# Rescheduling of the first two attention units' score maxima around the expert phase, with double-buffered down-projection PSUM

A Trainium2 kernel in raw Bass, reviewed for correctness before it was run.

## The reference

~~~python
import numpy as np
import jax
import jax.numpy as jnp
def _softmax(x, axis=-1):
    return jax.nn.softmax(x, axis=axis)
def _gelu(x):
    return jax.nn.gelu(x, approximate=True)
def _silu(x):
    return jax.nn.silu(x)
def _sigmoid(x):
    return jax.nn.sigmoid(x)
def _layernorm(x, axis=-1, eps=1e-05):
    m = jnp.mean(x, axis=axis, keepdims=True)
    v = jnp.var(x, axis=axis, keepdims=True)
    return (x - m) / jnp.sqrt(v + eps)
def _scatter_add(tgt, idx, src, axis=0):
    return tgt.at[idx].add(src)
def _segment_sum(src, seg, n):
    return jax.ops.segment_sum(src, seg, n)
kernel_name = 'mk_prb_d1_jaxref_r4_bb6ff9'
def setup_inputs(seed: int=0):
    np.random.seed(seed)
    _w = jnp.asarray
    def _L0_attn_setup():
        import jax, jax.numpy as jnp
        import numpy as np
        EMBED_DIM = 256
        NUM_HEADS = 16
        HEAD_DIM = EMBED_DIM // NUM_HEADS
        R = 8
        ALPHA = 32
        SCALING = ALPHA / R
        def _lora_linear(x, W, b, A, Bm):
            return x @ W.T + b + SCALING * (x @ A.T @ Bm.T)
        key = jax.random.key(seed)
        ks = jax.random.split(key, 12)
        d = EMBED_DIM
        s = 1.0 / np.sqrt(d)
        inp = {'x': jax.random.normal(ks[0], (4, 512, d), dtype=jnp.float32), 'Wq': jax.random.normal(ks[1], (d, d), dtype=jnp.float32) * s, 'bq': jax.random.normal(ks[2], (d,), dtype=jnp.float32) * s, 'Wk': jax.random.normal(ks[3], (d, d), dtype=jnp.float32) * s, 'bk': jax.random.normal(ks[4], (d,), dtype=jnp.float32) * s, 'Wv': jax.random.normal(ks[5], (d, d), dtype=jnp.float32) * s, 'bv': jax.random.normal(ks[6], (d,), dtype=jnp.float32) * s, 'Wo': jax.random.normal(ks[7], (d, d), dtype=jnp.float32) * s, 'bo': jax.random.normal(ks[8], (d,), dtype=jnp.float32) * s, 'Aq': jax.random.normal(ks[9], (R, d), dtype=jnp.float32) * s, 'Bq': jnp.zeros((d, R), dtype=jnp.float32), 'Av': jax.random.normal(ks[10], (R, d), dtype=jnp.float32) * s, 'Bv': jnp.zeros((d, R), dtype=jnp.float32)}
        return inp
    _L0_attn_in = _L0_attn_setup()
    def _L0_ffn_setup():
        import jax, jax.numpy as jnp
        import numpy as np
        EMBED = 256
        NUM_EXPERTS = 8
        TOP_K = 2
        key = jax.random.key(seed)
        ks = jax.random.split(key, 6)
        scale = EMBED ** (-0.5)
        return {'x': jax.random.normal(ks[0], (4, 1024, EMBED), jnp.float32), 'router_w': jax.random.normal(ks[1], (EMBED, NUM_EXPERTS), jnp.float32) * scale, 'router_b': jnp.zeros((NUM_EXPERTS,), jnp.float32), 'we_gate': jax.random.normal(ks[2], (NUM_EXPERTS, EMBED, EMBED), jnp.float32) * scale, 'we_up': jax.random.normal(ks[3], (NUM_EXPERTS, EMBED, EMBED), jnp.float32) * scale, 'we_down': jax.random.normal(ks[4], (NUM_EXPERTS, EMBED, EMBED), jnp.float32) * scale}
    _L0_ffn_in = _L0_ffn_setup()
    _d = {'L0_attn_x': _L0_attn_in['x'], 'L0_attn_Wq': _L0_attn_in['Wq'], 'L0_attn_bq': _L0_attn_in['bq'], 'L0_attn_Wk': _L0_attn_in['Wk'], 'L0_attn_bk': _L0_attn_in['bk'], 'L0_attn_Wv': _L0_attn_in['Wv'], 'L0_attn_bv': _L0_attn_in['bv'], 'L0_attn_Wo': _L0_attn_in['Wo'], 'L0_attn_bo': _L0_attn_in['bo'], 'L0_attn_Aq': _L0_attn_in['Aq'], 'L0_attn_Bq': _L0_attn_in['Bq'], 'L0_attn_Av': _L0_attn_in['Av'], 'L0_attn_Bv': _L0_attn_in['Bv'], 'L0_ffn_router_w': _L0_ffn_in['router_w'], 'L0_ffn_router_b': _L0_ffn_in['router_b'], 'L0_ffn_we_gate': _L0_ffn_in['we_gate'], 'L0_ffn_we_up': _L0_ffn_in['we_up'], 'L0_ffn_we_down': _L0_ffn_in['we_down']}
    _x0 = _d['L0_attn_x']
    _d['L0_attn_x'] = jax.random.normal(jax.random.fold_in(jax.random.key(seed), 1), (8, 512, 256), dtype=_x0.dtype)
    del _x0
    return _d
def reference(L0_attn_x, L0_attn_Wq, L0_attn_bq, L0_attn_Wk, L0_attn_bk, L0_attn_Wv, L0_attn_bv, L0_attn_Wo, L0_attn_bo, L0_attn_Aq, L0_attn_Bq, L0_attn_Av, L0_attn_Bv, L0_ffn_router_w, L0_ffn_router_b, L0_ffn_we_gate, L0_ffn_we_up, L0_ffn_we_down):
    def _L0_attn_ref(x, Wq, bq, Wk, bk, Wv, bv, Wo, bo, Aq, Bq, Av, Bv):
        import jax, jax.numpy as jnp
        import numpy as np
        EMBED_DIM = 256
        NUM_HEADS = 16
        HEAD_DIM = EMBED_DIM // NUM_HEADS
        R = 8
        ALPHA = 32
        SCALING = ALPHA / R
        def _lora_linear(x, W, b, A, Bm):
            return x @ W.T + b + SCALING * (x @ A.T @ Bm.T)
        B, T, C = x.shape
        H, D = (NUM_HEADS, HEAD_DIM)
        q = _lora_linear(x, Wq, bq, Aq, Bq)
        k = x @ Wk.T + bk
        v = _lora_linear(x, Wv, bv, Av, Bv)
        q = q.reshape(B, T, H, D).transpose(0, 2, 1, 3)
        k = k.reshape(B, T, H, D).transpose(0, 2, 1, 3)
        v = v.reshape(B, T, H, D).transpose(0, 2, 1, 3)
        scores = jnp.einsum('bhqd,bhkd->bhqk', q, k) / np.sqrt(D).astype(np.float32)
        weights = jax.nn.softmax(scores, axis=-1)
        out = jnp.einsum('bhqk,bhkd->bhqd', weights, v)
        out = out.transpose(0, 2, 1, 3).reshape(B, T, C)
        return out @ Wo.T + bo
    def _L0_ffn_ref(x, router_w, router_b, we_gate, we_up, we_down):
        import jax, jax.numpy as jnp
        import numpy as np
        EMBED = 256
        NUM_EXPERTS = 8
        TOP_K = 2
        x_shape = x.shape
        x_flat = x.reshape(-1, x_shape[-1])
        num_tokens = x_flat.shape[0]
        router_logits = x_flat @ router_w + router_b
        topk_weights, topk_indices = jax.lax.top_k(router_logits, k=TOP_K)
        topk_weights = jax.nn.softmax(topk_weights, axis=-1)
        token_idx_mesh = jnp.repeat(jnp.arange(num_tokens), TOP_K)
        expert_idx_mesh = topk_indices.reshape(-1)
        sort_permutation = jnp.argsort(expert_idx_mesh)
        sorted_expert_idx = expert_idx_mesh[sort_permutation]
        sorted_token_idx = token_idx_mesh[sort_permutation]
        group_sizes = jnp.bincount(sorted_expert_idx, length=NUM_EXPERTS)
        sorted_tokens = x_flat[sorted_token_idx]
        ff_gate = jax.lax.ragged_dot(sorted_tokens, we_gate, group_sizes)
        ff_up = jax.lax.ragged_dot(sorted_tokens, we_up, group_sizes)
        activated = jax.nn.silu(ff_gate) * ff_up
        ff_out = jax.lax.ragged_dot(activated, we_down, group_sizes)
        sorted_weights = topk_weights.reshape(-1)[sort_permutation]
        ff_out = ff_out * sorted_weights[:, None]
        output_flat = jnp.zeros_like(x_flat).at[sorted_token_idx].add(ff_out)
        return output_flat.reshape(x_shape)
    x = L0_attn_x
    xn = _layernorm(x, axis=-1)
    x = x + _L0_attn_ref(xn, L0_attn_Wq, L0_attn_bq, L0_attn_Wk, L0_attn_bk, L0_attn_Wv, L0_attn_bv, L0_attn_Wo, L0_attn_bo, L0_attn_Aq, L0_attn_Bq, L0_attn_Av, L0_attn_Bv) + _L0_ffn_ref(xn, L0_ffn_router_w, L0_ffn_router_b, L0_ffn_we_gate, L0_ffn_we_up, L0_ffn_we_down)
    return x
_drawn_inputs = setup_inputs
def setup_inputs(seed=0):
    import zlib
    import numpy as np
    out = dict(_drawn_inputs(seed))
    spreads = {'L0_attn_Bq': (0.0, 0.1), 'L0_attn_Bv': (0.0, 0.1), 'L0_ffn_router_b': (0.0, 0.1)}
    factors = {'L0_attn_bq': 4.854, 'L0_attn_bk': 8.0}
    for name, (base, spread) in spreads.items():
        noise = np.random.default_rng([zlib.crc32(name.encode()), seed]).standard_normal(out[name].shape)
        drawn = base * np.exp(spread * noise) if base else spread * noise
        out[name] = jnp.asarray(drawn.astype(out[name].dtype))
    for name, factor in factors.items():
        out[name] = (out[name] * factor).astype(out[name].dtype)
    return out
~~~

## The kernel before

This version passed the check below.

Parts that the change does not touch are left out, as marked.

~~~python
from contextlib import ExitStack
import concourse.bass as bass
from concourse import mybir
P = 128
ALU = mybir.AluOpType
ACT = mybir.ActivationFunctionType
X = mybir.AxisListType.X
F32 = mybir.dt.float32
F32R = mybir.dt.float32r
I32 = mybir.dt.int32
U32 = mybir.dt.uint32
B, T, C = 8, 512, 256
H, D, R = 16, 16, 8
E = 8
NTOK = B * T
TT = T // P
CC = C // P
G = 4
HG = H // G
UNITS = B * G
NS = HG * TT
STEPS = 2 * TT
EPS = 1e-5
LORA_SCALE = 4.0
ZROW = 96
KROWS = 98
REG_TILES = NTOK // P + 1
REG = REG_TILES * P
SLOT_TILES = 2 * NTOK // P + E
SPARE_TILES = E
ROWS = E * REG + SPARE_TILES * P
C_ID, C_TRI, C_ONE = 0, P, 2 * P
C_IOTA = 3 * P
C_BASE = C_IOTA + TT * E
C_THR = C_BASE + TT * E
C_LOW = C_THR + E * 32
C_P = C_LOW + E * E
C_PAD = C_P + 1
C_END = C_PAD + E
PLAN = {
# ... lines 41 to 44 left out
}
EPI = ["OT", "NT0", "NT1", "WO0", "WO1", "WO2", "WO3"]
LAST_BATCH = {"NT0", "NT1", "WO0", "WO1", "WO2", "WO3"}
KINDS = {"first": 0, "mid": 1, "last": B - 1}
def uses(kind, g, i):
    out = []
    for name in PLAN.get((g, i), []):
        if kind == "first" and (name in LAST_BATCH or (name == "OT" and g == 0)):
            continue
        if kind == "last" and name == "MT" and g == G - 1:
            continue
        out.append(name)
    return out
def listed(kind):
    return [(g, n) for g in range(G) for i in range(STEPS) for n in uses(kind, g, i)]
N_FIRST, N_MID, N_LAST = len(listed("first")), len(listed("mid")), len(listed("last"))
# ... lines 61 to 71 left out
def lora_attention_moe(nc, x, wqT, wkT, wvT, woT, bq, bk, bv, bo, aq, bqT, av, bvT, rw, rb, wg, wu, wd, cst, out):
    qk_scr = nc.dram_tensor("qk_scr", [2, H, 2, D, NTOK], F32).ap()
    v_scr = nc.dram_tensor("v_scr", [NTOK, C], F32).ap()
    xg_scr = nc.dram_tensor("xg_scr", [ROWS, C], F32).ap()
    yg_scr = nc.dram_tensor("yg_scr", [SLOT_TILES * P, C], F32).ap()
    tab_scr = nc.dram_tensor("tab_scr", [P, 2], I32).ap()
    ctx = ExitStack()
    with ctx:
        def sb(name, shape, dt=F32):
            return ctx.enter_context(nc.sbuf_tensor(name, shape, dt))
        def sem(name):
            return ctx.enter_context(nc.semaphore(name))
        def sems(*names):
            return [sem(n) for n in names]
        consts = sb("consts", [P, C_END])
# ... lines 87 to 142 left out
        tab_i = sb("tab_i", [P, 2], I32)
        tab_row = sb("tab_row", [1, 2 * P], I32)
        pad_f = sb("pad_f", [P, E])
        pad_i = sb("pad_i", [P, E], I32)
        zero_rows = sb("zero_rows", [P, C])
        stack = sb("stack", [P, G, 2, HG * T], F32R)
        q_now = sb("q_now", [ZROW, T], F32R)
        v_st = sb("v_st", [P, TT, C])
        v_aug = sb("v_aug", [P, G, TT, HG, 32])
        with nc.sbuf_tensor("wd_lo", [P, E, CC, C], F32R) as wd_lo:
            pass
        probs = sb("probs", [P, 2, HG * T])
        wgu_lo = stack[:, 2:4, :, :].rearrange("p g a n -> p (g a n)").rearrange("p (e k n) -> p e k n", e=E, k=CC)
        staged = v_aug[:, :, :, :, :].rearrange("p g t h d -> p (g t h d)")
# ... lines 157 to 179 left out
        s_ps = ctx.enter_context(nc.psum_tensor("s_ps", [P, 4, T], F32))
        st_ps = ctx.enter_context(nc.psum_tensor("st_ps", [P, 2, T], F32))
        o_ps = ctx.enter_context(nc.psum_tensor("o_ps", [P, T], F32))
        misc = ctx.enter_context(nc.psum_tensor("misc", [P, T], F32))
        p_ps, a_xt_ps, v_ps = s_ps[:, 0:2, :], s_ps[:, 2:4, :], st_ps
        rt_ps, rk_ps = o_ps, misc
        prep_ps = [misc, o_ps, p_ps[:, 0, :], p_ps[:, 1, :]]
        gu_ps, xt_ps, ht_ps = s_ps[:, 0:2, :], st_ps, [o_ps, misc]
        dn_ps = s_ps[:, 2, 0:C]
        early_ps = s_ps[:, 3, :]
        epi_banks = {"OT": misc, "NT0": s_ps[:, 0, :], "NT1": s_ps[:, 1, :], "WO0": s_ps[:, 2, :], "WO1": s_ps[:, 3, :],
                     "WO2": st_ps[:, 0, :], "WO3": st_ps[:, 1, :]}
        def bank_of(kind, name):
            if kind == "start":
                return early_ps
            return epi_banks[name] if kind == "epi" else misc
        w_in, staged_in, whi_done, wlo_done = sems("w_in", "staged_in", "whi_done", "wlo_done")
        settled, bvw, setup = sems("settled", "bvw", "setup")
        prep_full, prep_done = sems("prep_full", "prep_done")
        x_ld = sems("x_ld0", "x_ld1")
        ln_chain, guessed, newton_chain, rstd_done, ln_done = sems("ln_chain", "guessed", "newton_chain", "rstd_done", "ln_done")
# ... lines 201 to 204 left out
        rk_full, row_done, rank_chain, egap_done, pos_ready = sems("rk_full", "row_done", "rank_chain", "egap_done", "pos_ready")
        scattered, ct_full = sems("scattered", "ct_full")
        tab_chain, tab_ready, tab_out, tab_in, rows_ready = sems("tab_chain", "tab_ready", "tab_out", "tab_in", "rows_ready")
        halves_set, zeroed, pad_out, spare_out = sems("halves_set", "zeroed", "pad_out", "spare_out")
        xg_in = [sem(f"xg_in{s}") for s in range(4)]
        y_out = sems("y_out0", "y_out1")
        rows_in = [None] + [sem(f"rows_in{g}") for g in range(1, G)]
        ones_in, xlo_done, hlo_done = sems("ones_in", "xlo_done", "hlo_done")
        xt_full, xgT_done, gu_full, th_done, hg_chain, h_done = sems("xt_full", "xgT_done", "gu_full", "th_done", "hg_chain", "h_done")
        ht_full, hT_done, dn_full, y_done = sems("ht_full", "hT_done", "dn_full", "y_done")
        misc_full, misc_free = sems("misc_full", "misc_free")
        stack_in = [sem(f"stack_in{g}") for g in range(G)]
        max_in = [sem(f"max_in{g}") for g in range(G)]
        q_now_in = sem("q_now_in")
        s_full, max_done, st_full, exp_done = sems("s_full", "max_done", "st_full", "exp_done")
        av_done, vst_in, vaug_done, osb_ready = sems("av_done", "vst_in", "vaug_done", "osb_ready")
        mt_chain, ot_chain = sems("mt_chain", "ot_chain")
        posg_done, wg_done, yb_in, comb_chain, comb_done = sems("posg_done", "wg_done", "yb_in", "comb_chain", "comb_done")
        res_in, res_out = sems("res_in", "res_out")
        N_W = 15
        LO_SLOTS = (2, 3)
        STACK_DMAS = 5
        SETUPS = 2
        NEWTON = 3
        LN_LINKS, NEWTON_LINKS = TT + 4, 4 * NEWTON
        ROUTE_LINKS, RANK_LINKS = 10, 5
        COMB_LINKS = 3
        TABLE_LINKS = 13
        block = ctx.enter_context(nc.Block())
        def chain(eng, signal, start):
            n = [0]
            def link(ins):
                n[0] += 1
                ins.then_inc(signal, 1)
                eng.wait_ge(signal, start + n[0])
            return link, n
        def settle(eng):
            eng.sem_inc(settled, 1)
        def wait_if(eng, signal, value):
            if not isinstance(value, int) or value > 0:
                eng.wait_ge(signal, value)
        def projections(eng, body):
            body(0, 0, 3)
            with eng.Fori(0, (B - 4) // 2) as i:
                body(2 * i + 1, 1, 3)
                body(2 * i + 2, 0, 3)
            for a in range(B - 3, B):
                body(a, a % 2, min(3, B - 1 - a))
        def zero_pads(eng, experts):
            eng.wait_ge(zeroed, 1)
            eng.wait_ge(tab_ready, 1)
            rows = [eng.value_load(pad_i[0:1, e:e + 1], min_val=e * REG, max_val=e * REG + NTOK) for e in experts]
            for row in rows:
                eng.dma_start(xg_scr[bass.ds(row, P), :], zero_rows[:, :]).then_inc(pad_out, 16)
        def slot_tiles(eng, step, early=None, between=None):
            for s in (-2, -1, 0, 1):
                step(s, s // 2, s)
            for v in range(2):
                with eng.Fori(0, HG) as j:
                    for q in range(2 * TT):
                        step(8 * HG * v + 8 * j + (q + 2), 4 * HG * v + 4 * j + (q + 2) // 2, q + 2)
                        if early:
                            early(v, j, q)
                if between:
                    between(v)
            for s in range(2 * 8 * HG + 2, SLOT_TILES + 1):
                step(s, s // 2, s)
        def tiles_ahead(late, i, q):
            n = 2 * i + q
            if not late:
                return [n]
            return [2 * n - NS, 2 * n - NS + 1] if n >= NS // 2 else []
        def batches(eng, body):
            body(0, "first")
            with eng.Fori(1, B - 1) as b:
                body(b, "mid")
            body(B - 1, "last")
        def rows_of(dram, a):
            return dram[bass.ds(a * T, T), :].rearrange("(t p) c -> p t c", p=P)
        @block.sync
        def _(sp):
            def load_x(a, s):
                sp.dma_start(x_in[:, s, :, :], rows_of(x, a)).then_inc(x_ld[s], 16)
            def store_qk(a, m):
                sp.wait_ge(lo_done, 4 * a + (m + 1))
                settle(sp)
                for part, src in ((0, qk_hi), (1, qk_lo)):
                    sp.dma_start(qk_scr[m % 2, 8 * (m // 2):8 * (m // 2) + 8, part, :, bass.ds(a * T, T)],
                                 src[:, m % 2, :].bitcast(F32)).then_inc(qk_out[m % 2], 16)
            def load_stack(a, g):
                cols, hs = bass.ds(a * T, T), slice(HG * g, HG * g + HG)
                q_pair = qk_scr[0, hs, :, :, cols].rearrange("h l d n -> (l d) h n")
                k_pair = qk_scr[1, hs, :, :, cols].rearrange("h l d n -> (l d) h n")
                k_hi, k_lo = (qk_scr[1, hs, p, :, cols].rearrange("h d n -> d h n") for p in (0, 1))
                for row, j, src in ((0, 0, q_pair), (32, 0, q_pair), (0, 1, k_pair), (32, 1, k_lo), (48, 1, k_hi)):
                    dst = stack[row:row + src.shape[0], g, j, :].bitcast(F32).rearrange("p (h n) -> p h n", h=HG)
                    sp.dma_start(dst, src).then_inc(stack_in[g], 16)
            def load_max(b, g, freed):
                sp.wait_ge(misc_free, freed)
                for row, src in ((ZROW, nmax_hi), (ZROW + 1, nmax_lo)):
                    sp.dma_start(stack[row:row + 1, g, 0, :].bitcast(F32).rearrange("p (r q) -> p r q", r=NS),
# ... lines 306 to 320 left out
            def expert_weights(e):
                wait_if(sp, wlo_done, e)
                settle(sp)
                for src, dst in ((wg, staged_gu[:, :, 0:C]), (wu, staged_gu[:, :, C:2 * C]), (wd, staged_d)):
                    sp.dma_start(dst, src[bass.ds(e, 1), :, :].rearrange("e (k p) n -> p (e k) n", p=P)).then_inc(staged_in, 16)
            def fixed_rows(g, signal):
                for rows, j in ((slice(64, ZROW), slice(0, 2)), (slice(ZROW, KROWS), slice(1, 2))):
                    sp.dma_start(stack[rows, g, j, :].bitcast(F32), stack[rows, 0, j, :].bitcast(F32)).then_inc(signal, 16)
            def load_table():
                sp.wait_ge(tab_ready, 1)
# ... lines 331 to 334 left out
            def project(a, s, more):
                expert_weights(a)
                for m in range(2):
                    store_qk(a, m)
                if more == 3:
                    sp.wait_ge(ln_done, TT * a + 2 * TT)
                    settle(sp)
                    load_x(a + 3, 1 - s)
                if more == 0:
                    load_table()
                sp.wait_ge(v_copied, 2 * a + 2)
                settle(sp)
                sp.dma_start(rows_of(v_scr, a), v_out_st[:, :, :]).then_inc(v_out, 16)
                for m in range(2, 4):
                    store_qk(a, m)
            projections(sp, project)
# ... lines 351 to 360 left out
            def load_xg(s, c):
                n = sp.value_load(tab_row[0:1, bass.ds(2 * s, 1)], min_val=0, max_val=ROWS // P - 1)
                wait_if(sp, xt_full, s - 3)
                sp.dma_start(xg[:, c % 4, :], xg_t[bass.ds(n, 1), :, :].rearrange("o p c -> (o p) c")).then_inc(xg_in[c % 4], 16)
            def expert_step(s, half, c):
                if c == -2:
                    for k in range(3):
                        load_xg(k, k)
                if c + 5 < SLOT_TILES:
                    load_xg(s + 5, c + 5)
                if c == -2:
                    sp.wait_ge(v_out, 16 * B)
                    for q in range(2):
                        sp.wait_ge(qk_out[q], 64 * B)
                    sp.wait_ge(setup, SETUPS)
                    load_stack(0, 0)
                    fixed_rows(1, rows_in[1])
                    load_stack(0, 1)
                    load_v(0)
                if c == SLOT_TILES - 1:
                    sp.wait_ge(gu_full, SLOT_TILES)
                    for g in LO_SLOTS:
                        fixed_rows(g, rows_in[g])
                        load_stack(0, g)
                if c >= 1:
                    sp.wait_ge(y_done, s)
                    sp.dma_start(yg_scr[bass.ds(P * s - P, P), :], yt[:, (c - 1) % 2, :]).then_inc(y_out[(c - 1) % 2], 16)
            slot_tiles(sp, expert_step, between=lambda v: load_max(0, 0, 1) if v == 0 else None)
            def load_res(d):
                wait_if(sp, res_out, 16 * d)
                if not isinstance(d, int):
                    settle(sp)
                sp.dma_start(res, rows_of(x, d)).then_inc(res_in, 16)
            def store_out(d, freed):
                sp.wait_ge(misc_free, freed)
                if not isinstance(d, int):
                    settle(sp)
                sp.dma_start(rows_of(out, d), res).then_inc(res_out, 16)
            sp.wait_ge(dn_full, SLOT_TILES)
            for s in range(2):
                sp.wait_ge(y_out[s], 16 * (SLOT_TILES // 2))
            def attention(b, kind):
                if kind != "first":
                    sp.wait_ge(st_full, NS * G * b)
                    settle(sp)
                    load_stack(b, 3)
# ... lines 407 to 410 left out
                def next_stack(g):
                    sp.wait_ge(st_full, NS * G * b + NS * (g + 1))
                    settle(sp)
                    load_stack(b + 1, g)
# ... lines 415 to 432 left out
            for t in range(TT):
                sp.wait_ge(misc_free, misc_before(0, "epi", 0, f"WO{t}") + 1)
                sp.dma_start(out[(B - 1) * T + P * t:(B - 1) * T + P * t + P, :], res[:, t, :]).then_inc(res_out, 16)
            sp.wait_ge(res_out, 16 * (B - 1 + TT))
        @block.tensor
        def _(pe):
            pe.wait_ge(w_in, 16 * N_W)
            for k, (lo_a, lo_b) in enumerate(((aq_s, bqT_s), (av_s, bvT_s))):
                for c in range(CC):
                    last = pe.matmul(prep_ps[k][:, C * c:C * c + C], lo_a[:, P * c:P * c + P], lo_b[:, :], start=True, stop=True)
                last.then_inc(prep_full, 1)
            pe.matmul(prep_ps[2][:, 0:E], ones[0:1, :], rb_row[:, :], start=True, stop=True).then_inc(prep_full, 1)
            pe.wait_ge(bvw, 1)
            for k in range(CC):
                pe.matmul(prep_ps[3][:, 0:C], bv_wide[:, k, :], wo_s[:, k, :], start=(k == 0), stop=False)
            pe.matmul(prep_ps[3][:, 0:C], ones[0:1, :], bo_row[:, :], start=False, stop=True).then_inc(prep_full, 1)
            def transpose_x(a, s):
                pe.wait_ge(ln_done, TT * a + TT)
# ... lines 451 to 461 left out
            def project(a, s, more):
# ... lines 463 to 477 left out
                for m in range(4):
# ... lines 479 to 483 left out
                    if m == 1:
                        ranks(a)
                        if more == 0:
                            pe.wait_ge(logits_done, B)
                            pe.matmul(rt_ps[:, 0:E], ones, seen[:, :], start=True, stop=True).then_inc(ct_full, 1)
                    if m == 2 and more:
                        transpose_x(a + 1, 1 - s)
            transpose_x(0, 0)
            pe.wait_ge(prep_done, 4)
            projections(pe, project)
            def use(b, kind, g, name):
                bank = bank_of(kind, name)
                after = {"NT1": "NT0", "WO1": "WO0", "WO2": "WO0", "WO3": "WO0"}.get(name, name) if kind == "epi" else name
                wait_if(pe, misc_free, misc_before(b, kind, g, after))
                if name == "MT":
                    u1, par = (0, 0) if kind == "start" else (G * b + g + 1, (g + 1) % 2)
                    pe.wait_ge(max_done, NS * (u1 + 1))
                    last = pe.transpose(bank[0:NS, 0:P], nmax[:, par, :], ident)
                elif name == "OT":
# ... lines 503 to 514 left out
                last.then_inc(misc_full, 1)
            def score(v, g, k):
                j, t = k // TT, k % TT
                wait_if(pe, max_done, NS * v + (k - 3))
                pe.matmul(s_ps[:, k % 4, :], stack[0:ZROW, g, 0, T * j + P * t:T * j + P * t + P],
                          stack[0:ZROW, g, 1, T * j:T * j + T], start=True, stop=True).then_inc(s_full, 1)
            pe.wait_ge(row_done, B)
            pe.wait_ge(lo_done, 4 * B)
            pe.wait_ge(v_copied, 2 * B)
            pe.wait_ge(xnT_done, 2 * B)
            pe.wait_ge(wlo_done, E)
            pe.wait_ge(tab_in, 16)
            pe.wait_ge(tab_ready, 1)
            expert_reg = [pe.alloc_register(f"expert_{k}") for k in range(4)]
            def expert_of(c):
                return pe.snap(expert_reg[c % 4], min_val=0, max_val=E - 1)
            def transpose_tile(s, half, c):
                pe.wait_ge(xg_in[c % 4], tile_loads(s, c))
                wait_if(pe, xlo_done, s - 1)
                for k in range(CC):
                    last = pe.transpose(xt_ps[:, c % 2, P * k:P * k + P], xg[:, c % 4, P * k:P * k + P], ident)
# ... lines 536 to 538 left out
            def load_expert(s, c):
                pe.reg_load(expert_reg[c % 4], tab_row[0:1, bass.ds(2 * s + 1, 1)])
            def product(dst, xT, w_hi, w_lo, e, between=None):
                for k in range(CC):
                    if k == CC - 1 and between:
# ... lines 544 to 548 left out
            def gate_up(s, c):
                e = expert_of(c)
                pe.wait_ge(xlo_done, s + 1)
                wait_if(pe, h_done, s - 1)
                next_expert = (lambda: load_expert(s + 1, c + 1)) if c + 1 < SLOT_TILES else None
                product(gu_ps[:, c % 2, :], xgT[:, c % 2, :, :], wgu_hi, wgu_lo, e, next_expert).then_inc(gu_full, 1)
            def transpose_hidden(s, c):
                pe.wait_ge(h_done, s + 1)
                wait_if(pe, hlo_done, s - 1)
                for k in range(CC):
                    last = pe.transpose(ht_ps[c % 2][:, P * k:P * k + P], hid[:, c % 2, P * k:P * k + P], ident)
                last.then_inc(ht_full, 1)
            def down(s, c):
                e = expert_of(c)
                pe.wait_ge(hlo_done, s + 1)
                wait_if(pe, y_done, s)
                product(dn_ps, hidT[:, c % 2, :, :], wd_hi, wd_lo, e).then_inc(dn_full, 1)
            def expert_step(s, half, c):
                if c == 1:
                    pe.wait_ge(stack_in[0], 16 * STACK_DMAS)
                if 0 <= c + 1 < SLOT_TILES:
                    gate_up(s + 1, c + 1)
                if 0 <= c < SLOT_TILES:
                    transpose_hidden(s, c)
                if c + 3 < SLOT_TILES:
                    transpose_tile(s + 3, half, c + 3)
                if c >= 1:
                    down(s - 1, c - 1)
            load_expert(0, 0)
            transpose_tile(0, 0, 0)
            def early(v, j, q):
                t = q // 2
                if q == 0:
                    pe.wait_ge(q_now_in, j + (HG * v + 1))
                if q % 2 == 0:
                    pe.matmul(early_ps, q_now[:, P * t:P * t + P], stack[0:ZROW, v, 1, bass.ds(T * j, T)],
                              start=True, stop=True).then_inc(s_full, 1)
                else:
                    pe.wait_ge(max_done, TT * j + (NS * v + t + 1))
                    settle(pe)
            def between(v):
                if v == 0:
                    use(0, "start", 0, "MT")
                    pe.wait_ge(misc_free, 1)
                    pe.wait_ge(stack_in[1], 16 * STACK_DMAS)
                    pe.wait_ge(rows_in[1], 16 * 2)
            slot_tiles(pe, expert_step, early, between)
            def score_t(u, g, n):
                t, j = n // HG, n % HG
                wait_if(pe, exp_done, NS * u + (n - 1))
                pe.matmul(st_ps[:, n % 2, :], stack[0:KROWS, g, 1, T * j + P * t:T * j + P * t + P],
                          stack[0:KROWS, g, 0, T * j:T * j + T], start=True, stop=True).then_inc(st_full, 1)
            def attend(w, g, t, half):
                if t == 0 and half == 0:
                    pe.wait_ge(vaug_done, w + 1)
                    wait_if(pe, osb_ready, w)
                pe.wait_ge(exp_done, NS * w + HG * (t + 1))
                n = T // 2 * half
                for j in range(HG):
# ... lines 608 to 610 left out
                if half == 1:
                    last.then_inc(av_done, 1)
            pe.wait_ge(y_done, SLOT_TILES)
            pe.wait_ge(hlo_done, SLOT_TILES)
            pe.wait_ge(h_done, SLOT_TILES)
            def attention(b, kind):
                for g in range(G):
                    u = G * b + g
                    ahead = kind != "last" or g < 2
                    for i in range(STEPS):
                        late = kind == "first" and g == 0
                        if i == 0:
                            pe.wait_ge(max_in[g], 32 * b + 32)
                        if i == (STEPS // 2 if late else 0):
                            if kind == "first" and g < 2:
                                pe.wait_ge(rows_in[g + 2], 16 * 2)
                            if ahead:
                                a = b if g < 2 else b + 1
                                pe.wait_ge(stack_in[(g + 2) % G], 16 * STACK_DMAS * a + 16 * STACK_DMAS)
                        for q in range(2):
                            score_t(u, g, 2 * i + q)
                            if ahead:
                                for k in tiles_ahead(late, i, q):
                                    score(u + 2, (g + 2) % G, k)
                            if q == 0:
                                for name in uses(kind, g, i):
                                    use(b, kind, g, name)
                            elif i >= 2:
                                attend(u, g, i // 2 - 1, i % 2)
                            elif kind != "first" or g > 0:
# ... lines 641 to 647 left out
        def _(act):
# ... lines 649 to 656 left out
            def project(a, s, more):
# ... lines 658 to 661 left out
                for m in range(4):
                    act.wait_ge(qk_full, 4 * a + (m + 1))
                    wait_if(act, qk_out[m % 2], 64 * a + 32 * (m // 2))
                    act.activation(qk_hi[:, m % 2, :], p_ps[:, m % 2, :], ACT.Identity,
                                   bias=bias_qk[:, m % 2, m // 2:m // 2 + 1]).then_inc(hi_done, 1)
# ... lines 667 to 672 left out
                for src, dst in ((staged_gu, wgu_hi), (staged_d, wd_hi)):
                    act.copy(dst[:, bass.ds(a, 1), :, :].rearrange("p e k n -> p (e k) n"), src).then_inc(whi_done, 1)
                if more == 0:
                    zero_pads(act, range(E // 2, E))
# ... lines 677 to 679 left out
            def tokens_high(s, c):
                act.wait_ge(xt_full, s + 1)
                wait_if(act, gu_full, s - 1)
                act.copy(xgT[:, c % 2, 0, :], xt_ps[:, c % 2, 0:C]).then_inc(xgT_done, 1)
            def expert_step(s, half, c):
                p = c % 2
                if 0 <= c + 1 < SLOT_TILES:
                    act.wait_ge(gu_full, s + 2)
                    wait_if(act, h_done, s)
                    act.activation(th[:, 1 - p, :], gu_ps[:, 1 - p, 0:C], ACT.Tanh, scale=0.5).then_inc(th_done, 1)
                if 0 <= c < SLOT_TILES:
                    act.wait_ge(ht_full, s + 1)
                    wait_if(act, dn_full, s - 1)
                    act.copy(hidT[:, p, 0, :], ht_ps[p][:, 0:C]).then_inc(hT_done, 1)
                if c + 3 < SLOT_TILES:
                    tokens_high(s + 3, c + 3)
            for q in range(2):
                act.wait_ge(qk_out[q], 64 * B)
            tokens_high(0, 0)
            slot_tiles(act, expert_step)
            def use(b, kind, g, name):
                if name in ("NT0", "NT1"):
                    act.wait_ge(misc_full, misc_before(b, kind, g, name) + 1)
                    act.copy(onT[:, int(name[2]), :], bank_of(kind, name)[:, :]).then_inc(misc_free, 1)
            def out_copy(w):
                act.wait_ge(av_done, TT * (w + 1))
                if isinstance(w, int) and w == 0:
                    for s in range(2):
                        act.wait_ge(y_out[s], 16 * (SLOT_TILES // 2))
                wait_if(act, ot_chain, w)
                act.copy(o_sb, o_ps[:, :]).then_inc(osb_ready, 1)
            act.wait_ge(dn_full, SLOT_TILES)
            def attention(b, kind):
                for g in range(G):
                    u = G * b + g
                    for i in range(STEPS):
                        for q in range(2):
                            n = 2 * i + q
                            t, j = n // HG, n % HG
                            if n == 4 and (kind != "first" or g > 0):
                                out_copy(u - 1)
                            act.wait_ge(st_full, NS * u + (n + 1))
                            if j == 0:
                                wait_if(act, av_done, TT * u + (t - 1))
# ... lines 724 to 732 left out
        def _(dve):
# ... lines 734 to 878 left out
            projections(dve, project)
            def use(b, kind, g, name):
                n, bank = misc_before(b, kind, g, name) + 1, bank_of(kind, name)
                if name == "MT":
                    dve.wait_ge(misc_full, n)
                    v = 0 if kind == "start" else G * b + g + 1
                    if kind != "start":
                        dve.wait_ge(max_in[g], 32 * b + 32)
                    dve.tensor_copy(nmax_hi[:, :], bank[0:NS, 0:P]).then_inc(mt_chain, 1)
                    dve.wait_ge(mt_chain, v + 1)
                    dve.tensor_tensor(nmax_lo[:, :], bank[0:NS, 0:P], nmax_hi[:, :].bitcast(F32), ALU.subtract).then_inc(misc_free, 1)
                elif name == "OT":
                    w, gw = (UNITS - 1, G - 1) if kind == "epi" else (G * b + g - 1, (g - 1) % G)
# ... lines 892 to 896 left out
                    dve.tensor_tensor(dst, o4[:, :, :, 0:D], rden[:, :, :, :].to_broadcast([P, TT, HG, D]), ALU.mult)\
                       .then_inc(misc_free, 1)
                elif name[0:2] == "WO":
                    t = int(name[2])
                    d = B - 1 if kind == "epi" else b - 1
                    dve.wait_ge(misc_full, n)
                    if t == 0:
                        dve.wait_ge(comb_done, d + 1)
                    dve.tensor_tensor(res[:, t, :], bank[:, 0:C], res[:, t, :], ALU.add).then_inc(misc_free, 1)
            def maxima(v, g, k):
                dve.wait_ge(s_full, NS * v + (k + 1))
                dve.tensor_reduce(nmax[:, g % 2, k:k + 1], s_ps[:, k % 4, :], X, ALU.max, negate=True).then_inc(max_done, 1)
            def tokens_low(s, c):
                dve.wait_ge(xgT_done, s + 1)
                q = c % 2
                dve.tensor_tensor(xgT[:, q, 1, :], xt_ps[:, q, 0:C], xgT[:, q, 0, :].bitcast(F32), ALU.subtract).then_inc(xlo_done, 1)
            def expert_step(s, half, c):
                p = c % 2
                if 0 <= c + 1 < SLOT_TILES:
# ... lines 916 to 919 left out
                    wait_if(dve, ht_full, s)
                    dve.tensor_tensor(hid[:, 1 - p, :], gu_ps[:, 1 - p, C:2 * C], hg[:, 1 - p, :], ALU.mult).then_inc(h_done, 1)
                if 0 <= c < SLOT_TILES:
                    dve.wait_ge(hT_done, s + 1)
                    dve.tensor_tensor(hidT[:, p, 1, :], ht_ps[p][:, 0:C], hidT[:, p, 0, :].bitcast(F32), ALU.subtract).then_inc(hlo_done, 1)
                if c + 3 < SLOT_TILES:
                    tokens_low(s + 3, c + 3)
                if c >= 1:
                    dve.wait_ge(dn_full, s)
                    q = (c - 1) % 2
                    wait_if(dve, y_out[q], 16 * ((s - 1) // 2) if isinstance(s, int) else 8 * s - (8 if q == 0 else 16))
                    dve.tensor_copy(yt[:, q, :], dn_ps).then_inc(y_done, 1)
            tokens_low(0, 0)
            def early(v, j, q):
                if q % 2 == 0:
                    k = TT * j + q // 2
                    dve.wait_ge(s_full, TT * j + (NS * v + q // 2 + 1))
                    dve.tensor_reduce(nmax[:, v, bass.ds(k, 1)], early_ps, X, ALU.max, negate=True).then_inc(max_done, 1)
            def between(v):
                if v == 0:
                    use(0, "start", 0, "MT")
            slot_tiles(dve, expert_step, early, between)
            output_rows()
            for s in range(2):
                dve.wait_ge(y_out[s], 16 * (SLOT_TILES // 2))
            def attention(b, kind):
                for g in range(G):
                    for i in range(STEPS):
                        if kind != "last" or g < 2:
                            for q in range(2):
                                for k in tiles_ahead(kind == "first" and g == 0, i, q):
                                    maxima(G * b + g + 2, g, k)
                        for name in uses(kind, g, i):
                            use(b, kind, g, name)
            batches(dve, attention)
            for name in EPI:
                use(0, "epi", 0, name)
        @block.gpsimd
        def _(pool):
# ... lines 959 to 980 left out
            refine(0, 0)
            pool.memset(stack[64:ZROW, 0, :, :].rearrange("p a n -> p (a n)").bitcast(F32), 0.0).then_inc(setup, 1)
            pool.memset(stack[ZROW:KROWS, 0, 1, :].bitcast(F32), 1.0).then_inc(setup, 1)
            pool.wait_ge(setup, SETUPS)
            refine(1, 1)
            projections(pool, project)
            def place_v(b, g):
                pool.wait_ge(vst_in, 16 * b + 16)
                wait_if(pool, av_done, TT * G * b + (TT * g - 12) if not isinstance(b, int) or b > 0 else 0)
                settle(pool)
                src = v_st[:, :, D * HG * g:D * HG * g + D * HG].rearrange("p t (h d) -> p t h d", h=HG)
                pool.tensor_copy(v_aug[:, g, :, :, 0:D], src).then_inc(vaug_done, 1)
            def gather(b):
                settle(pool)
                pool.tensor_copy(pos_g[:, :], y_row[:, bass.ds(2 * TT * b, 2 * TT)]).then_inc(posg_done, 1)
                pool.tensor_copy(w_g[:, :], w_all[:, bass.ds(TT * b, TT), :].rearrange("p t c -> p (t c)")).then_inc(wg_done, 1)
                pool.wait_ge(posg_done, b + 1)
                settle(pool)
# ... lines 999 to 1016 left out
                last = pool.tensor_tensor(res, res, y2[:, :, 1, :], ALU.add)
                last.then_inc(comb_done, 1)
                pool.wait_ge(comb_done, b + 1)
            pool.wait_ge(wlo_done, E)
            pool.memset(v_aug[:, :, :, :, :].rearrange("p g t h d -> p (g t h) d")[:, :, D:32], 1.0).then_inc(ones_in, 1)
            pool.wait_ge(ones_in, 1)
            for v in range(2):
                pool.wait_ge(stack_in[v], 16 * STACK_DMAS)
                if v == 1:
                    pool.wait_ge(rows_in[1], 16 * 2)
                with pool.Fori(0, HG) as j:
                    pool.tensor_copy(q_now[:, :], stack[0:ZROW, v, 0, bass.ds(T * j, T)].bitcast(F32)).then_inc(q_now_in, 1)
                    pool.wait_ge(s_full, TT * j + (NS * v + TT))
                    settle(pool)
            for g in range(G - 1):
                place_v(0, g)
            pool.wait_ge(rows_ready, 1)
            for s in range(2):
                pool.wait_ge(y_out[s], 16 * (SLOT_TILES // 2))
            def attention(b, kind):
                place_v(b, G - 1)
# ... lines 1038 to 1045 left out
def _constants():
# ... lines 1047 to 1051 left out
    c[:, C_IOTA:C_IOTA + TT * E] = np.tile(np.arange(E), TT)
    c[:, C_BASE:C_BASE + TT * E] = np.tile(np.arange(E) * REG, TT)
    c[:, C_THR:C_THR + E * 32] = np.tile(np.arange(32) * P, E)
# ... lines 1055 to 1058 left out
def kernel(**inputs):
# ... lines 1060 to 1072 left out
    for name, v in given.items():
        arrays[f"in_{name}"] = np.ascontiguousarray(v)
        args.append(nc.dram_tensor(f"in_{name}", v.shape, mybir.dt.from_np(v.dtype), kind="ExternalInput").ap())
    args.append(nc.dram_tensor("out_0", (NTOK, C), F32, kind="ExternalOutput").ap())
# ... lines 1077 to 1080 left out
~~~

## The change

The score maxima of unit 0 are computed in one burst between the projections and the expert tiles, instead of being threaded through the expert loop with a staged query copy. Unit 1's score tiles move into the first attention group, which now issues two look-ahead tiles per transposed score tile: first unit 1, then unit 2. That frees the PSUM bank the early scores held, so the down projection gets two banks and may run one tile ahead of its copy. The expert loop becomes a single flat loop, and `q_now`, its semaphore and the GpSimd staging loop are removed.

~~~diff
--- before.py
+++ after.py
@@ -47,10 +47,12 @@
 LAST_BATCH = {"NT0", "NT1", "WO0", "WO1", "WO2", "WO3"}
 KINDS = {"first": 0, "mid": 1, "last": B - 1}
 def uses(kind, g, i):
     out = []
+    if kind == "first" and g == 0:
+        return ["MT"] if i == 5 else []
     for name in PLAN.get((g, i), []):
-        if kind == "first" and (name in LAST_BATCH or (name == "OT" and g == 0)):
+        if kind == "first" and name in LAST_BATCH:
             continue
         if kind == "last" and name == "MT" and g == G - 1:
             continue
         out.append(name)
@@ -145,9 +147,8 @@
         pad_f = sb("pad_f", [P, E])
         pad_i = sb("pad_i", [P, E], I32)
         zero_rows = sb("zero_rows", [P, C])
         stack = sb("stack", [P, G, 2, HG * T], F32R)
-        q_now = sb("q_now", [ZROW, T], F32R)
         v_st = sb("v_st", [P, TT, C])
         v_aug = sb("v_aug", [P, G, TT, HG, 32])
         with nc.sbuf_tensor("wd_lo", [P, E, CC, C], F32R) as wd_lo:
             pass
@@ -183,16 +184,12 @@
         misc = ctx.enter_context(nc.psum_tensor("misc", [P, T], F32))
         p_ps, a_xt_ps, v_ps = s_ps[:, 0:2, :], s_ps[:, 2:4, :], st_ps
         rt_ps, rk_ps = o_ps, misc
         prep_ps = [misc, o_ps, p_ps[:, 0, :], p_ps[:, 1, :]]
-        gu_ps, xt_ps, ht_ps = s_ps[:, 0:2, :], st_ps, [o_ps, misc]
-        dn_ps = s_ps[:, 2, 0:C]
-        early_ps = s_ps[:, 3, :]
+        gu_ps, dn_ps, xt_ps, ht_ps = s_ps[:, 0:2, :], s_ps[:, 2:4, :], st_ps, [o_ps, misc]
         epi_banks = {"OT": misc, "NT0": s_ps[:, 0, :], "NT1": s_ps[:, 1, :], "WO0": s_ps[:, 2, :], "WO1": s_ps[:, 3, :],
                      "WO2": st_ps[:, 0, :], "WO3": st_ps[:, 1, :]}
         def bank_of(kind, name):
-            if kind == "start":
-                return early_ps
             return epi_banks[name] if kind == "epi" else misc
         w_in, staged_in, whi_done, wlo_done = sems("w_in", "staged_in", "whi_done", "wlo_done")
         settled, bvw, setup = sems("settled", "bvw", "setup")
         prep_full, prep_done = sems("prep_full", "prep_done")
@@ -207,16 +204,14 @@
         tab_chain, tab_ready, tab_out, tab_in, rows_ready = sems("tab_chain", "tab_ready", "tab_out", "tab_in", "rows_ready")
         halves_set, zeroed, pad_out, spare_out = sems("halves_set", "zeroed", "pad_out", "spare_out")
         xg_in = [sem(f"xg_in{s}") for s in range(4)]
         y_out = sems("y_out0", "y_out1")
-        rows_in = [None] + [sem(f"rows_in{g}") for g in range(1, G)]
-        ones_in, xlo_done, hlo_done = sems("ones_in", "xlo_done", "hlo_done")
+        first_rows_in, rows_in, ones_in, xlo_done, hlo_done = sems("first_rows_in", "rows_in", "ones_in", "xlo_done", "hlo_done")
         xt_full, xgT_done, gu_full, th_done, hg_chain, h_done = sems("xt_full", "xgT_done", "gu_full", "th_done", "hg_chain", "h_done")
         ht_full, hT_done, dn_full, y_done = sems("ht_full", "hT_done", "dn_full", "y_done")
         misc_full, misc_free = sems("misc_full", "misc_free")
         stack_in = [sem(f"stack_in{g}") for g in range(G)]
         max_in = [sem(f"max_in{g}") for g in range(G)]
-        q_now_in = sem("q_now_in")
         s_full, max_done, st_full, exp_done = sems("s_full", "max_done", "st_full", "exp_done")
         av_done, vst_in, vaug_done, osb_ready = sems("av_done", "vst_in", "vaug_done", "osb_ready")
         mt_chain, ot_chain = sems("mt_chain", "ot_chain")
         posg_done, wg_done, yb_in, comb_chain, comb_done = sems("posg_done", "wg_done", "yb_in", "comb_chain", "comb_done")
@@ -255,26 +250,22 @@
             eng.wait_ge(tab_ready, 1)
             rows = [eng.value_load(pad_i[0:1, e:e + 1], min_val=e * REG, max_val=e * REG + NTOK) for e in experts]
             for row in rows:
                 eng.dma_start(xg_scr[bass.ds(row, P), :], zero_rows[:, :]).then_inc(pad_out, 16)
-        def slot_tiles(eng, step, early=None, between=None):
+        def slot_tiles(eng, step):
             for s in (-2, -1, 0, 1):
                 step(s, s // 2, s)
-            for v in range(2):
-                with eng.Fori(0, HG) as j:
-                    for q in range(2 * TT):
-                        step(8 * HG * v + 8 * j + (q + 2), 4 * HG * v + 4 * j + (q + 2) // 2, q + 2)
-                        if early:
-                            early(v, j, q)
-                if between:
-                    between(v)
-            for s in range(2 * 8 * HG + 2, SLOT_TILES + 1):
+            turns = (SLOT_TILES - 4) // 8
+            with eng.Fori(0, turns) as i:
+                for c in range(2, 10):
+                    step(8 * i + c, 4 * i + c // 2, c)
+            for s in range(8 * turns + 2, SLOT_TILES + 1):
                 step(s, s // 2, s)
-        def tiles_ahead(late, i, q):
+        def tiles_ahead(kind, g, i, q):
             n = 2 * i + q
-            if not late:
-                return [n]
-            return [2 * n - NS, 2 * n - NS + 1] if n >= NS // 2 else []
+            if kind != "first" or g > 0:
+                return [(2, n)]
+            return [(1 + m // NS, m % NS) for m in (2 * n, 2 * n + 1)]
         def batches(eng, body):
             body(0, "first")
             with eng.Fori(1, B - 1) as b:
                 body(b, "mid")
@@ -340,8 +331,12 @@
                     sp.wait_ge(ln_done, TT * a + 2 * TT)
                     settle(sp)
                     load_x(a + 3, 1 - s)
                 if more == 0:
+                    sp.wait_ge(setup, SETUPS)
+                    for q in range(2):
+                        sp.wait_ge(qk_out[q], 64 * a)
+                    load_stack(0, 0)
                     load_table()
                 sp.wait_ge(v_copied, 2 * a + 2)
                 settle(sp)
                 sp.dma_start(rows_of(v_scr, a), v_out_st[:, :, :]).then_inc(v_out, 16)
@@ -371,22 +366,21 @@
                 if c == -2:
                     sp.wait_ge(v_out, 16 * B)
                     for q in range(2):
                         sp.wait_ge(qk_out[q], 64 * B)
-                    sp.wait_ge(setup, SETUPS)
-                    load_stack(0, 0)
-                    fixed_rows(1, rows_in[1])
+                    load_max(0, 0, 1)
+                    fixed_rows(1, first_rows_in)
                     load_stack(0, 1)
                     load_v(0)
                 if c == SLOT_TILES - 1:
                     sp.wait_ge(gu_full, SLOT_TILES)
                     for g in LO_SLOTS:
-                        fixed_rows(g, rows_in[g])
+                        fixed_rows(g, rows_in)
                         load_stack(0, g)
                 if c >= 1:
                     sp.wait_ge(y_done, s)
                     sp.dma_start(yg_scr[bass.ds(P * s - P, P), :], yt[:, (c - 1) % 2, :]).then_inc(y_out[(c - 1) % 2], 16)
-            slot_tiles(sp, expert_step, between=lambda v: load_max(0, 0, 1) if v == 0 else None)
+            slot_tiles(sp, expert_step)
             def load_res(d):
                 wait_if(sp, res_out, 16 * d)
                 if not isinstance(d, int):
                     settle(sp)
@@ -521,11 +515,17 @@
             pe.wait_ge(row_done, B)
             pe.wait_ge(lo_done, 4 * B)
             pe.wait_ge(v_copied, 2 * B)
             pe.wait_ge(xnT_done, 2 * B)
+            pe.wait_ge(stack_in[0], 16 * STACK_DMAS)
+            for k in range(NS):
+                score(0, 0, k)
+            use(0, "start", 0, "MT")
             pe.wait_ge(wlo_done, E)
             pe.wait_ge(tab_in, 16)
             pe.wait_ge(tab_ready, 1)
+            pe.wait_ge(max_done, NS)
+            pe.wait_ge(misc_free, 1)
             expert_reg = [pe.alloc_register(f"expert_{k}") for k in range(4)]
             def expert_of(c):
                 return pe.snap(expert_reg[c % 4], min_val=0, max_val=E - 1)
             def transpose_tile(s, half, c):
@@ -560,13 +560,11 @@
                 last.then_inc(ht_full, 1)
             def down(s, c):
                 e = expert_of(c)
                 pe.wait_ge(hlo_done, s + 1)
-                wait_if(pe, y_done, s)
-                product(dn_ps, hidT[:, c % 2, :, :], wd_hi, wd_lo, e).then_inc(dn_full, 1)
+                wait_if(pe, y_done, s - 1)
+                product(dn_ps[:, c % 2, 0:C], hidT[:, c % 2, :, :], wd_hi, wd_lo, e).then_inc(dn_full, 1)
             def expert_step(s, half, c):
-                if c == 1:
-                    pe.wait_ge(stack_in[0], 16 * STACK_DMAS)
                 if 0 <= c + 1 < SLOT_TILES:
                     gate_up(s + 1, c + 1)
                 if 0 <= c < SLOT_TILES:
                     transpose_hidden(s, c)
@@ -575,25 +573,9 @@
                 if c >= 1:
                     down(s - 1, c - 1)
             load_expert(0, 0)
             transpose_tile(0, 0, 0)
-            def early(v, j, q):
-                t = q // 2
-                if q == 0:
-                    pe.wait_ge(q_now_in, j + (HG * v + 1))
-                if q % 2 == 0:
-                    pe.matmul(early_ps, q_now[:, P * t:P * t + P], stack[0:ZROW, v, 1, bass.ds(T * j, T)],
-                              start=True, stop=True).then_inc(s_full, 1)
-                else:
-                    pe.wait_ge(max_done, TT * j + (NS * v + t + 1))
-                    settle(pe)
-            def between(v):
-                if v == 0:
-                    use(0, "start", 0, "MT")
-                    pe.wait_ge(misc_free, 1)
-                    pe.wait_ge(stack_in[1], 16 * STACK_DMAS)
-                    pe.wait_ge(rows_in[1], 16 * 2)
-            slot_tiles(pe, expert_step, early, between)
+            slot_tiles(pe, expert_step)
             def score_t(u, g, n):
                 t, j = n // HG, n % HG
                 wait_if(pe, exp_done, NS * u + (n - 1))
                 pe.matmul(st_ps[:, n % 2, :], stack[0:KROWS, g, 1, T * j + P * t:T * j + P * t + P],
@@ -617,22 +599,24 @@
                 for g in range(G):
                     u = G * b + g
                     ahead = kind != "last" or g < 2
                     for i in range(STEPS):
-                        late = kind == "first" and g == 0
                         if i == 0:
                             pe.wait_ge(max_in[g], 32 * b + 32)
-                        if i == (STEPS // 2 if late else 0):
-                            if kind == "first" and g < 2:
-                                pe.wait_ge(rows_in[g + 2], 16 * 2)
+                            if kind == "first" and g == 0:
+                                pe.wait_ge(stack_in[1], 16 * STACK_DMAS)
+                                pe.wait_ge(first_rows_in, 16 * 2)
+                        if i == (STEPS // 2 if kind == "first" and g == 0 else 0):
+                            if kind == "first" and g == 0:
+                                pe.wait_ge(rows_in, 16 * 2 * len(LO_SLOTS))
                             if ahead:
                                 a = b if g < 2 else b + 1
                                 pe.wait_ge(stack_in[(g + 2) % G], 16 * STACK_DMAS * a + 16 * STACK_DMAS)
                         for q in range(2):
                             score_t(u, g, 2 * i + q)
                             if ahead:
-                                for k in tiles_ahead(late, i, q):
-                                    score(u + 2, (g + 2) % G, k)
+                                for n, k in tiles_ahead(kind, g, i, q):
+                                    score(u + n, (g + n) % G, k)
                             if q == 0:
                                 for name in uses(kind, g, i):
                                     use(b, kind, g, name)
                             elif i >= 2:
@@ -905,8 +889,11 @@
                     dve.tensor_tensor(res[:, t, :], bank[:, 0:C], res[:, t, :], ALU.add).then_inc(misc_free, 1)
             def maxima(v, g, k):
                 dve.wait_ge(s_full, NS * v + (k + 1))
                 dve.tensor_reduce(nmax[:, g % 2, k:k + 1], s_ps[:, k % 4, :], X, ALU.max, negate=True).then_inc(max_done, 1)
+            for k in range(NS):
+                maxima(0, 0, k)
+            use(0, "start", 0, "MT")
             def tokens_low(s, c):
                 dve.wait_ge(xgT_done, s + 1)
                 q = c % 2
                 dve.tensor_tensor(xgT[:, q, 1, :], xt_ps[:, q, 0:C], xgT[:, q, 0, :].bitcast(F32), ALU.subtract).then_inc(xlo_done, 1)
@@ -927,29 +914,21 @@
                 if c >= 1:
                     dve.wait_ge(dn_full, s)
                     q = (c - 1) % 2
                     wait_if(dve, y_out[q], 16 * ((s - 1) // 2) if isinstance(s, int) else 8 * s - (8 if q == 0 else 16))
-                    dve.tensor_copy(yt[:, q, :], dn_ps).then_inc(y_done, 1)
+                    dve.tensor_copy(yt[:, q, :], dn_ps[:, q, 0:C]).then_inc(y_done, 1)
             tokens_low(0, 0)
-            def early(v, j, q):
-                if q % 2 == 0:
-                    k = TT * j + q // 2
-                    dve.wait_ge(s_full, TT * j + (NS * v + q // 2 + 1))
-                    dve.tensor_reduce(nmax[:, v, bass.ds(k, 1)], early_ps, X, ALU.max, negate=True).then_inc(max_done, 1)
-            def between(v):
-                if v == 0:
-                    use(0, "start", 0, "MT")
-            slot_tiles(dve, expert_step, early, between)
+            slot_tiles(dve, expert_step)
             output_rows()
             for s in range(2):
                 dve.wait_ge(y_out[s], 16 * (SLOT_TILES // 2))
             def attention(b, kind):
                 for g in range(G):
                     for i in range(STEPS):
                         if kind != "last" or g < 2:
                             for q in range(2):
-                                for k in tiles_ahead(kind == "first" and g == 0, i, q):
-                                    maxima(G * b + g + 2, g, k)
+                                for n, k in tiles_ahead(kind, g, i, q):
+                                    maxima(G * b + g + n, g + n, k)
                         for name in uses(kind, g, i):
                             use(b, kind, g, name)
             batches(dve, attention)
             for name in EPI:
@@ -1019,16 +998,8 @@
                 pool.wait_ge(comb_done, b + 1)
             pool.wait_ge(wlo_done, E)
             pool.memset(v_aug[:, :, :, :, :].rearrange("p g t h d -> p (g t h) d")[:, :, D:32], 1.0).then_inc(ones_in, 1)
             pool.wait_ge(ones_in, 1)
-            for v in range(2):
-                pool.wait_ge(stack_in[v], 16 * STACK_DMAS)
-                if v == 1:
-                    pool.wait_ge(rows_in[1], 16 * 2)
-                with pool.Fori(0, HG) as j:
-                    pool.tensor_copy(q_now[:, :], stack[0:ZROW, v, 0, bass.ds(T * j, T)].bitcast(F32)).then_inc(q_now_in, 1)
-                    pool.wait_ge(s_full, TT * j + (NS * v + TT))
-                    settle(pool)
             for g in range(G - 1):
                 place_v(0, g)
             pool.wait_ge(rows_ready, 1)
             for s in range(2):
~~~

## The check

The check is the build for the chip, then a run in the instruction-level simulator with its race detector on. The run must end, and the outputs must be finite and agree with the reference within bounds. The ways it can end:

A. it passes
B. a data race: two accesses to the same memory (SBUF, PSUM or DRAM) that nothing orders, a PSUM bank conflict among them
C. a semaphore race: a wait that different increments can meet, or an increment or clear that is not ordered with a wait and can change what the wait sees
D. deadlock or hang: instructions wait on each other for ever, whether the build finds the cycle, the simulator stops, or the run times out
E. NaN or inf turns up in an output or on the way
F. wrong values: finite, but they differ from the reference by more than the check allows
G. a read of memory that was never written or still holds another tile's data, or an access out of bounds
H. the build refuses the kernel: no space, an operand or instruction that the hardware rules do not allow, or a check of the builder such as low-precision accumulation
I. the chip stops the program with an error

## The review, before the run

**Stack slot 0 loaded inside projection 7.** SP now calls `load_stack(0, 0)` when `more == 0`, after `sp.wait_ge(qk_out[q], 64 * a)` with a = 7, so 448. Its own stores for m = 0 and 1 of batch 7 are already in flight on the same semaphores, which makes this the doubtful wait.
- ACT waits for `64 * a + 32 * (m // 2)` = 448 before writing `qk_hi` for (7, 0) and (7, 1).
- SP issues those stores only after `lo_done` 29 and 30, which follow from that.
- So 448 was reached by older stores alone, and later increments cannot stand in for them.

The load reads columns 0:512 of `qk_scr`, while the stores in flight write 3584:4096, so the bytes are disjoint. The two `part` stores already interleave in the same way in the passing version. The fixed rows are covered by `setup` >= 2. GpSimd's early memset of rows 64:98 of slot 0 argues against a full-height projection buffer sharing that slot.

**PSUM for the opening scores.** `score(0, 0, k)` writes all four `s_ps` banks.
- Banks 0 and 1 (`p_ps`) are released by `lo_done` 32, and banks 2 and 3 (`a_xt_ps`) by `xnT_done` 16.
- Reuse inside the burst waits for `max_done >= k - 3`.
- The start MT now lands in `misc`, which was `rk_ps`. PE has waited for `row_done` 8 and then `max_done` 16, and DVE raises the latter only after its projections.
- Before the experts, `max_done` 16 frees the `gu_ps` and `dn_ps` banks. `misc_free` 1 frees `misc` for `ht_ps[1]`.

**Circular waits.** SP blocks in `load_max(0, 0, 1)` at c = -2 until `misc_free` 1. That needs DVE's MT, PE's 16 scores and `stack_in[0]` = 80, all issued earlier. Loads for tiles 0 to 3 are already queued, so there is no cycle. DVE runs its maxima before `tokens_low(0, 0)`, and PE runs scores before `transpose_tile(0, 0, 0)`, so the orders match.

**Flat tile loop.** `turns` = (72 - 4) // 8 = 8. The loop covers s = 2..65 and the tail 66..72, as before. Parities of c and s agree because the stride is 8.

**Down projection.** Tile t waits for `y_done >= t - 1`, so tile t - 2 has left bank t % 2. DVE reads `dn_ps[:, q, 0:C]` with q = (c - 1) % 2, the same bank. The in-loop value is 0 on the first trip, and the existing `y_out` wait already produces such a zero. PE's `y_done` 72 and `h_done` 72 clear `s_ps` before attention.

**First attention group.** m runs 0..31: unit 1 for i = 0..3, unit 2 for i = 4..7.
- PE and DVE use the same `tiles_ahead` list, so `s_full` and `max_done` stay contiguous from 16.
- MT at i = 5 needs `max_done` 32, reached after i = 3. DVE reaches its MT after tiles 20..23. PE issues 22 and 23 after its transpose, which does not depend on DVE's MT at that point.
- Unit 1 uses `nmax` parity 1 and unit 2 parity 0, which the start MT already read. Unit 3 overwrites parity 1 only after DVE has passed unit 1's MT.
- `nmax_hi` and `nmax_lo` are rewritten only after `max_in[0]` 32.

**Row semaphores.** `first_rows_in` gets 2 × 16 = 32 and the wait is 32. `rows_in` gets 2 slots × 2 × 16 = 64 and the wait is for all 64. Sharing that semaphore is safe because no partial count is used. `stack_in[2]` is awaited at i = 4 and `stack_in[3]` at g = 1.

**GpSimd.** `place_v` for g = 0..2 now runs earlier. It still follows `wlo_done` 8 (the staging alias) and `vst_in` 16. The ones memset already touched `v_aug` at this stage.

**Counts and numerics.** In `first`, group 0 should still list one MT, so `N_FIRST` and the `misc` counts hold. The arithmetic is unchanged.

Least trust: the `qk_out` wait with stores outstanding, and hidden SP lines that follow MT's position.

A 0.87, B 0.04, C 0.03, D 0.03, E 0.003, F 0.01, G 0.007, H 0.008, I 0.002

Forecast: A

## The result

The version passed the check.

## Why

The run passed. The version before the change passed too, but lines that the change leaves alone can still meet a new order; the orders below are read from the code. The slips named are not run.

**Early load of slot 0.** `load_stack(0, 0)` now runs in projection 7, after `sp.wait_ge(qk_out[q], 64 * a)` with a = 7, which is 448. Stores (7, 0) and (7, 1) are already issued on those semaphores. ACT writes their `qk_hi` data only after `64 * a + 32 * (m // 2)` = 448, and SP stores only after `lo_done` 29 and 30. So the older stores alone had reached 448. The load reads token columns 0 to 511, while stores in flight write 3584 to 4095.

**Opening scores in PSUM.** The burst uses all four banks of `s_ps`, which hold `p_ps` and `a_xt_ps` during projections. It stands below `pe.wait_ge(lo_done, 4 * B)` and `pe.wait_ge(xnT_done, 2 * B)`. Placed above them, it could overwrite projection results still being read. The expert tiles reuse those banks only after `pe.wait_ge(max_done, NS)`. `misc` is covered by PE's wait for `misc_free` 1; DVE also issues its start MT before `tokens_low(0, 0)`, whose increment the first gate/up product needs.

**Down projection.** Tile t waits for `y_done >= t - 1`, so tile t - 2 has been copied. PE writes `dn_ps[:, c % 2, 0:C]`, and DVE reads the same bank for that tile through q = (c - 1) % 2. Relaxing the wait while keeping one bank would have let PE overwrite tile t - 1 before its copy.

**First attention group.** `tiles_ahead` yields m = 0..31: unit 1 for i = 0..3, unit 2 for i = 4..7. PE and DVE walk the same list. At the turn, unit 2's k = 0 waits for `max_done` 32 - 3 = 29, the count after unit 1's k = 12, the last user of that bank.

Had DVE kept `G*b + g + 2` for every tile, it would wait for `s_full` 33 at the first tile. PE would stop at unit 1's k = 4, waiting for `max_done` 17, and neither would move.

**Position of the MT.** The transpose needs `max_done` 32. PE issues unit 1's last tile, m = 15, in the second half of i = 3. An MT at i = 3 comes before that tile in PE's order, so PE would wait for a maximum it had not yet fed. From i = 4 on it is safe, and the code uses i = 5. Unit 1 sits in `nmax` parity 1, which unit 3 overwrites only after DVE's MT.

**Semaphore totals.** `first_rows_in` receives 32 and is awaited at 32. `rows_in` receives 64 from two slots and is awaited at `16 * 2 * len(LO_SLOTS)` = 64. Waiting for 32 there could have been met by increments from either slot.

**Tile loop.** `turns` = (72 - 4) // 8 = 8, so the loop covers steps 2 to 65 and the tail 66 to 72, as before.

**Not settled.** `PLAN`, `misc_before`, the later `load_max` calls and the aliases in lines 157 to 179 are left out. The pass shows that they agree with the MT at `i = 5` and the early load, not by which line. No run shows whether the new schedule is faster.

## On a chip

The simulator pass does not show that the new schedule is faster on a chip, and no chip run is shown. The Trainium skill's PSUM page says two engines on one bank and quadrant at once raise an error, with no stall, so the two `dn_ps` banks and the four score banks rest on the orders, by semaphore and within each engine, read from the code above.

## The review in hindsight

The forecast was right. Two steps decided it. One was the argument that 448 on `qk_out` must come from older stores, because ACT waits for that value before the newer stores can exist. The other was the expansion of `tiles_ahead` into m = 0..31 for both engines, with the MT at i = 5 set against `max_done` 32.

One step was weaker than it sounded: "GpSimd's early memset of rows 64:98 of slot 0 argues against a full-height projection buffer sharing that slot." That says nothing of a buffer sharing only rows 0 to 63, the very rows the early load writes. The lines that would settle it are left out, and the pass rather than the argument closed it.

The review rightly let `misc_free` 1 carry the freeing of `misc`. It checked that the MT position works but did not state the earliest position at which the `max_done` wait can be met, i = 4.

## What to carry to other kernels

When look-ahead work is doubled up in one group, expand the issue list for producer and consumer, and find the first step at which the count a later instruction needs has already been issued ahead of it on its own engine. When a wait is relaxed by one tile, check that the buffer gained a second bank and that writer and reader pick the same one for each tile. When a load is moved to a point where more DMAs are in flight on the semaphore it waits for, show that the awaited count can come only from the older ones; the Trainium skill's DMA page warns that a later DMA's early engine completions can fill an earlier one's count.
